# A change to a kernel

A Trainium2 kernel in raw Bass. Each change is traced through the code before it is run; then its result is given, and at the end why.

## The inputs

From the reference program:

~~~python
kernel_name = 'mk_vit_tower_d1_tok_img512_r4_4118a8'
~~~

The reference program's inputs, by name, type and shape:

~~~text
x: float32 [64, 3, 176, 208]
L0_tok_W: float32 [128, 768]
L0_tok_b: float32 [128]
L0_tok_cls_token: float32 [1, 1, 128]
L0_tok_pos_emb: float32 [1, 144, 1]
L0_attn_Wq: float32 [128, 128]
L0_attn_Wk: float32 [128, 128]
L0_attn_Wv: float32 [128, 128]
L0_attn_Wb: float32 [8, 128]
L0_attn_mixing: float32 [8, 128]
L0_attn_Wd: float32 [128, 128]
L0_attn_bd: float32 [128]
L0_ffn_gate_w: float32 [16, 128]
L0_ffn_expert_bias: float32 [16]
L0_ffn_shared_gate_up: float32 [256, 128]
L0_ffn_shared_down: float32 [128, 128]
L0_ffn_expert_gate_up: float32 [16, 256, 128]
L0_ffn_expert_down: float32 [16, 128, 128]
~~~

## The kernel

This version passes the check below. Parts that the changes do not touch are left out, as marked.

~~~python
from contextlib import ExitStack
import concourse.bass as bass
from concourse import mybir
F32 = mybir.dt.float32
F32R = mybir.dt.float32r
I32 = mybir.dt.int32
ALU = mybir.AluOpType
ACT = mybir.ActivationFunctionType
AX = mybir.AxisListType
D = 128
B = 64
NP = 143
L = NP + 1
T = B * L
PK = 6
IMG_LOAD = 2
H = 8
DH = D // H
PAIR = 2 * L
PAIRS = B // 2
HL = H * L
QT = HL // 128
SC = L // 2
TC = 512
TILES = T // TC
E = 16
NE = E + 1
TOPK = 3
EPS = 1e-5
LOWEST = -3.0e38
XN = 4
XC = 384
XT = XN * XC
XSTEPS = T // XT
def after(eng, sem, n):
    if not isinstance(n, int) or n > 0:
        eng.wait_ge(sem, n)
def norm_stage(nc, name, resid, xn, centre, mean_col, select, eye, eps, loads=()):
    N = 3
    Q = N * TC // 128
    STEPS = TILES // N
    with ExitStack() as ctx:
        def sb(what, shape, dt=F32):
            return ctx.enter_context(nc.sbuf_tensor(f"{name}_{what}", shape, dt))
        def sem(what):
            return ctx.enter_context(nc.semaphore(f"{name}_{what}"))
# ... lines 47 to 50 left out
        inv = sb("inv", [128, 128])
        inv_rows = sb("inv_rows", [128, 128])
        cen_ps = ctx.enter_context(nc.psum_tensor(f"{name}_cen_ps", [D, N, TC], F32))
        inv_ps = ctx.enter_context(nc.psum_tensor(f"{name}_inv_ps", [D, N, TC], F32))
        var_ps = ctx.enter_context(nc.psum_tensor(f"{name}_var_ps", [128, 512], F32))
        turn_ps = ctx.enter_context(nc.psum_tensor(f"{name}_turn_ps", [128, 512], F32))
        x_high, x_split, centred, squared = sem("x_high"), sem("x_split"), sem("centred"), sem("squared")
        var_ready, std_ready, inv_ready = sem("var_ready"), sem("std_ready"), sem("inv_ready")
        loaded = sem("loaded")
        turned, rows_ready, spread, normed = sem("turned"), sem("rows_ready"), sem("spread"), sem("normed")
        block = ctx.enter_context(nc.Block())
        def steps(eng, step):
            for i in range(2):
                step(i, i, False)
            with eng.Fori(1, STEPS // 2 - 1) as i:
                step(i * 2, 0, False)
                step(i * 2 + 1, 1, False)
            for i in range(STEPS - 2, STEPS):
                step(i, i % 2, i == STEPS - 1)
        @block.tensor
        def _(pe):
            def centring(i, k):
                pe.wait_ge(x_split, i * N + k + 1)
                after(pe, squared, (i - 1) * N + k + 1)
                pe.matmul(cen_ps[:, k, :], centre[:, :], x_hi[:, k, :], start=True, stop=False)
                pe.matmul(cen_ps[:, k, :], centre[:, :], x_lo[:, k, :], start=False, stop=True).then_inc(centred, 1)
            def step(i, par, last):
                after(pe, std_ready, i)
                for k in range(N):
                    pe.wait_ge(squared, i * N + k + 1)
                    for q in range(4 * k, 4 * k + 4):
                        mm = pe.matmul(var_ps[:, q:q + 1], sq[:, k, bass.ts(q % 4, 128)], mean_col[:, :],
                                       start=True, stop=True, skip_group_check=True)
                mm.then_inc(var_ready, 1)
                if not last:
                    centring(i + 1, 0)
                    centring(i + 1, 1)
                pe.wait_ge(inv_ready, i + 1)
                pe.transpose(turn_ps[:, 0:128], inv[:, :], eye[:, :]).then_inc(turned, 1)
                if not last:
                    centring(i + 1, 2)
                pe.wait_ge(rows_ready, i + 1)
                for k in range(N):
                    after(pe, normed, (i - 1) * N + k + 1)
                    for q in range(4 * k, 4 * k + 4):
                        mm = pe.matmul(inv_ps[:, k, bass.ts(q % 4, 128)], select[:, q, :], inv_rows[:, :],
                                       start=True, stop=True, skip_group_check=True)
                    mm.then_inc(spread, 1)
            for k in range(N):
                centring(0, k)
            steps(pe, step)
        @block.scalar
        def _(act):
            def step(i, par, last):
                for k in range(N):
                    act.wait_ge(centred, i * N + k + 1)
                    after(act, var_ready, i)
                    act.activation(sq[:, k, :], cen_ps[:, k, :], ACT.Square)
                    after(act, normed, (i - 2) * N + k + 1)
                    act.activation(cen[:, par, k, :], cen_ps[:, k, :], ACT.Copy).then_inc(squared, 1)
                act.wait_ge(var_ready, i + 1)
                after(act, inv_ready, i)
                act.activation(std[:, :], var_ps[:, 0:Q], ACT.Sqrt, bias=eps[:, 0:1]).then_inc(std_ready, 1)
            steps(act, step)
        @block.sync
        def _(sp):
            for dst, src in loads:
                sp.dma_start(dst, src).then_inc(loaded, 16)
            if loads:
                sp.wait_ge(loaded, 16 * len(loads))
        @block.gpsimd
        def _(pool):
            def low_parts(i):
                for k in range(N):
                    pool.wait_ge(x_high, i * N + k + 1)
                    pool.tensor_tensor(x_lo[:, k, :], resid[:, bass.ds(i * (N * TC) + k * TC, TC)],
                                       x_hi[:, k, :].bitcast(F32), ALU.subtract).then_inc(x_split, 1)
            low_parts(0)
            with pool.Fori(1, STEPS) as i:
                low_parts(i)
        @block.vector
        def _(dve):
            def high_parts(i):
                for k in range(N):
                    after(dve, centred, (i - 1) * N + k + 1)
                    dve.tensor_scalar(x_hi[:, k, :], resid[:, bass.ds(i * (N * TC) + k * TC, TC)], 1.0, None,
                                      ALU.mult).then_inc(x_high, 1)
            def step(i, par, last):
                dve.wait_ge(std_ready, i + 1)
                after(dve, turned, i)
                dve.reciprocal(inv[:, 0:Q], std[:, :]).then_inc(inv_ready, 1)
                dve.wait_ge(turned, i + 1)
                after(dve, spread, i * N)
                dve.tensor_copy(inv_rows[:, :], turn_ps[:, 0:128]).then_inc(rows_ready, 1)
                if not isinstance(i, int) or i < STEPS - 2:
                    high_parts(i + 2)
                for k in range(N):
                    dve.wait_ge(spread, i * N + k + 1)
                    dve.tensor_tensor(xn[:, bass.ds(i * (N * TC) + k * TC, TC)], cen[:, par, k, :],
                                      inv_ps[:, k, :], ALU.mult).then_inc(normed, 1)
            dve.memset(inv[:, Q:128], 0.0)
            high_parts(0)
            high_parts(1)
            steps(dve, step)
def tower(nc, xp, w_tok, cols, pos, wq, wk, wv_t, wd_t, gate_t, ebias, egu_t, ed_t, ident, centring, powers, out):
    LC = IMG_LOAD * NP
    outer = ExitStack()
    with outer:
        def sb(name, shape, dt=F32):
            return outer.enter_context(nc.sbuf_tensor(name, shape, dt))
        resid = sb("resid", [D, T])
        xn = sb("xn", [D, T])
        gu_hi = sb("gu_hi", [D, NE, 2 * D], F32R)
        gu_lo = sb("gu_lo", [D, NE, 2 * D], F32R)
        b_hi = sb("b_hi", [D, H, D], F32R)
        b_lo = sb("b_lo", [D, H, D], F32R)
        centre = sb("centre", [D, D], F32R)
        select = sb("select", [D, 12, D])
        mean_col = sb("mean_col", [D, 1])
        ones = sb("ones", [D, D])
        eps = sb("eps", [D, 1])
        eye = sb("eye", [D, D])
        wv_sb = sb("wv_sb", [D, D])
        wd_sb = sb("wd_sb", [D, D])
        gw_sb = sb("gw_sb", [D, E])
        eb_sb = sb("eb_sb", [128, E])
# ... lines 177 to 180 left out
        gates_dram = nc.dram_tensor("gates_dram", (XSTEPS, E, XT), F32, kind="Internal").ap()
        with ExitStack() as ctx:
            def sb2(name, shape, dt=F32):
                return ctx.enter_context(nc.sbuf_tensor(name, shape, dt))
            def sem(name):
                return ctx.enter_context(nc.semaphore(name))
# ... lines 187 to 193 left out
            emb_ps = ctx.enter_context(nc.psum_tensor("emb_ps", [D, 4, 512], F32))
            b_ps = ctx.enter_context(nc.psum_tensor("b_ps", [D, 2, 512], F32))
# ... lines 196 to 208 left out
            LOADS = B // IMG_LOAD
            @block.sync
            def _(sp):
                sp.dma_start(wt_sb[:, :, :], w_tok.rearrange("k p d -> p k d")).then_inc(wt_in, 16)
                sp.dma_start(col_sb[:, :], cols).then_inc(pos_in, 16)
                sp.dma_start(posb[:, :], pos.partition_broadcast(D)).then_inc(pos_in, 16)
                def load(i):
                    for s in range(4):
                        after(sp, mm_done, (i - 1) * 4 + s + 1)
                        sp.dma_start(patches[:, s, :, :],
                                     xp[bass.ds(i * 4 + s, 1)].rearrange("o p k n -> (o p) k n")).then_inc(load_in[s], 16)
                load(0)
                with sp.Fori(1, LOADS // 4) as i:
                    load(i)
            @block.scalar
            def _(act):
                act.dma_start(wq_sb[:, :], wq).then_inc(attn_in, 16)
                act.dma_start(wk_sb[:, :], wk).then_inc(attn_in, 16)
                act.dma_start(wv_sb[:, :], wv_t).then_inc(rest_in, 16)
                act.dma_start(wd_sb[:, :], wd_t).then_inc(rest_in, 16)
                act.dma_start(gw_sb[:, :], gate_t).then_inc(rest_in, 16)
                act.dma_start(eye[:, :], ident).then_inc(rest_in, 16)
                act.dma_start(centre_raw[:, :], centring).then_inc(rest_in, 16)
                act.dma_start(eb_sb[:, :], ebias.partition_broadcast(128)).then_inc(rest_in, 16)
                act.dma_start(pow_sb[:, :], powers).then_inc(rest_in, 16)
                for h in range(0, H, 4):
                    act.wait_ge(b_ready, h // 4 + 1)
                    act.activation(b_hi[:, h:h + 4, :], b_ps[:, h // 4, :].rearrange("p (a b) -> p a b", a=4),
                                   ACT.Copy).then_inc(b_high, 1)
                act.wait_ge(rest_in, 16 * 7)
                act.activation(centre[:, :], centre_raw[:, :], ACT.Copy)
                for q in range(12):
                    act.activation(select[:, q, :], eye[:, q:q + 1].broadcast_to([D, D]), ACT.Copy)
            @block.gpsimd
            def _(pool):
                pool.memset(mean_col[:, :], 1.0 / D)
                pool.memset(ones[:, :], 1.0)
                pool.memset(eps[:, :], EPS)
            @block.tensor
            def _(pe):
                for h in range(H):
                    pe.wait_ge(wkm_ready, h + 1)
                    mm = pe.matmul(b_ps[:, h // 4, bass.ts(h % 4, D)], wq_sb[:, :], wkm[:, h, :],
                                   start=True, stop=True, skip_group_check=True)
                    if h % 4 == 3:
                        mm.then_inc(b_ready, 1)
                pe.wait_ge(wt_in, 16)
                def step(i):
                    for s in range(4):
                        pe.wait_ge(load_in[s], i * 16 + 16)
                        after(pe, stored, (i - 1) * 4 + s + 1)
                        for k in range(PK):
                            mm = pe.matmul(emb_ps[:, s, 0:LC], wt_sb[:, k, :], patches[:, s, k, :],
                                           start=(k == 0), stop=(k == PK - 1))
                        mm.then_inc(mm_done, 1)
                step(0)
                with pe.Fori(1, LOADS // 4) as i:
                    step(i)
# ... lines 267 to 290 left out
        with ExitStack() as ctx:
            def sb3(name, shape, dt=F32):
                return ctx.enter_context(nc.sbuf_tensor(name, shape, dt))
            def sem(name):
                return ctx.enter_context(nc.semaphore(name))
# ... lines 296 to 306 left out
            ps = ctx.enter_context(nc.psum_tensor("attn_ps", [128, 8, 512], F32))
# ... lines 308 to 328 left out
            ORDER = [("s", 0, 0), ("s", 0, 1), ("s", 0, 2), ("y", 0), ("s", 1, 0), ("y", 1), ("y", 2), ("s", 1, 1),
# ... lines 330 to 332 left out
            Y_BY_VECTOR = [0, 1, 2, 3, 4, 6]
            ADD_AT = (0, 1)
            INVERT_AFTER = [("t", 0, 1), ("t", 0, 3)]
            T_BY_VECTOR = [(0, 0), (0, 1), (0, 3), (0, 5), (1, 1), (1, 3), (1, 5)]
# ... lines 337 to 356 left out
            def _(pool):
                def one_round(j, par):
                    if has(j, 0, PAIRS - 2):
                        low_part(j + 1)
                    if has(j, 0, PAIRS - 1):
                        for m in range(2):
                            pool.wait_ge(inv_ready, j * 2 + m + 1)
                            pool.tensor_tensor(probs[:, par, m, :, :], probs[:, par, m, :, :],
                                               inv_sum[:, par, m, :].unsqueeze(2).broadcast_to([128, QT, L]),
                                               ALU.mult).then_inc(probs_ready, 1)
                def low_part(j):
                    pool.wait_ge(x_high, j + 1)
                    pool.tensor_tensor(x_lo[:, :], x_st[:, :], x_hi[:, :].bitcast(F32),
                                       ALU.subtract).then_inc(split_done, 1)
                low_part(0)
                rounds(pool, one_round)
# ... lines 373 to 488 left out
            def _(dve):
                def copy_x(j):
                    src = xn[:, bass.ds(j * PAIR, PAIR)]
                    dve.tensor_scalar(x_st[:, :], src, 1.0, None, ALU.mult)
                    dve.tensor_scalar(x_hi[:, :], src, 1.0, None, ALU.mult).then_inc(x_high, 1)
                def store_v(j, par):
                    values = ps[0:SC, 6, :].rearrange("s (q j o c) -> s q j o c", q=4, j=4, o=2)
# ... lines 496 to 498 left out
                def add_output(j):
                    dve.wait_ge(o_ready, j + 1)
                    cols_ = resid[:, bass.ds(j * PAIR, PAIR)]
                    dve.scalar_tensor_tensor(cols_, ps[:, 7, 0:PAIR], col_sb[:, 2:3], cols_,
                                             ALU.add, ALU.add).then_inc(added, 1)
                def invert(j, par, m):
                    dve.wait_ge(exp_done, j * 2 + m + 1)
                    dve.reciprocal(inv_sum[:, par, m, :], row_sum[:, par, m, :]).then_inc(inv_ready, 1)
                def one_round(j, par):
                    if has(j, 0, PAIRS - 1):
# ... lines 509 to 514 left out
                    for what, *arg in ORDER:
                        if what == "s" and has(j, 0, PAIRS - 1):
# ... lines 517 to 520 left out
                            dve.tensor_reduce(neg_max[:, par, m, 3 * g:3 * g + 3],
                                              ps[:, 3 * m + g, 0:3 * L].rearrange("p (a l) -> p a l", a=3),
                                              AX.X, ALU.max, negate=True).then_inc(max_ready, 1)
                        store(dve, j, par, True, what, *arg)
                        if (what, *arg) in INVERT_AFTER and has(j, 0, PAIRS - 1):
# ... lines 526 to 534 left out
        down_hi = sb("down_hi", [D, NE, D], F32R)
        down_lo = sb("down_lo", [D, NE, D], F32R)
        raw = ExitStack()
        gu_raw = raw.enter_context(nc.sbuf_tensor("gu_raw", [D, NE, 2 * D], F32))
        down_raw = raw.enter_context(nc.sbuf_tensor("down_raw", [D, NE, D], F32))
        norm_stage(nc, "norm2", resid, xn, centre, mean_col, select, eye, eps,
                   [(gu_raw[:, :, :], egu_t), (down_raw[:, :, :], ed_t)])
        with ExitStack() as ctx:
            def sb4(name, shape, dt=F32):
                return ctx.enter_context(nc.sbuf_tensor(name, shape, dt))
            def sem(name):
                return ctx.enter_context(nc.semaphore(name))
            N = 3
            Q = N * TC // 128
            W = E + 8
            note = sb4("note", [D, 1])
            x_copy = sb4("x_copy", [D, N, TC])
# ... lines 552 to 557 left out
            counts = sb4("counts", [1, XSTEPS * Q * E])
            taken = sb4("taken", [1, XSTEPS, E])
# ... lines 560 to 567 left out
            tok_ps = ctx.enter_context(nc.psum_tensor("tok_ps", [128, 512], F32))
            gate_ps = ctx.enter_context(nc.psum_tensor("gate_ps", [E, N, TC], F32))
            count_ps = ctx.enter_context(nc.psum_tensor("count_ps", [128, 512], F32))
            count_ready = sem("count_ready")
            weights_high = sem("weights_high")
            x_copied = sem("x_copied")
            x_used = sem("x_used")
            aff_ready = sem("aff_ready")
            dve_step = sem("dve_step")
            gate_ready = sem("gate_ready")
            gate_turned = sem("gate_turned")
            gate_stored = sem("gate_stored")
            gate_out = sem("gate_out")
            counted = sem("counted")
            flagged = sem("flagged")
            block = ctx.enter_context(nc.Block())
            STEPS = TILES // N
            @block.tensor
            def _(pe):
                def logits(i):
                    after(pe, aff_ready, i)
                    for k in range(N):
                        pe.wait_ge(x_copied, i * N + k + 1)
                        for j in range(4):
                            mm = pe.matmul(tok_ps[:, bass.ts(4 * k + j, E)], x_copy[:, k, bass.ts(j, 128)], gw_sb[:, :],
                                           start=True, stop=True, skip_group_check=True)
                        mm.then_inc(x_used, 1)
                def turn_gates(i):
                    pe.wait_ge(gate_ready, i + 1)
                    pe.matmul(count_ps[0:1, 0:Q * E], ones[:, 0:1], chosen[:, :, :].rearrange("p q e -> p (q e)"),
                              start=True, stop=True).then_inc(count_ready, 1)
                    for k in range(N):
                        after(pe, gate_stored, (i - 1) * N + k + 1)
                        for j in range(4):
                            mm = pe.transpose(gate_ps[:, k, bass.ts(j, 128)], gate[:, 4 * k + j, :], eye[:, :])
                        mm.then_inc(gate_turned, 1)
                logits(0)
                logits(1)
                turn_gates(0)
                with pe.Fori(1, STEPS - 1) as i:
                    logits(i + 1)
                    turn_gates(i)
                turn_gates(STEPS - 1)
            @block.scalar
            def _(act):
                def affinities(i):
                    act.wait_ge(x_used, i * N + N)
                    after(act, gate_ready, i)
                    act.activation(aff[:, :, :], tok_ps[:, 0:Q * E].rearrange("p (q e) -> p q e", e=E),
                                   ACT.Sigmoid).then_inc(aff_ready, 1)
                def store_gates(i):
                    after(act, gate_out, i * 16)
                    for k in range(N):
                        act.wait_ge(gate_turned, i * N + k + 1)
                        act.activation(gate_t_sb[:, k, :], gate_ps[:, k, :], ACT.Identity).then_inc(gate_stored, 1)
                def copy_x(i):
                    after(act, x_used, i * N)
                    act.activation(note[:, :], eps[:, :], ACT.Copy)
                    for k in range(N):
                        act.activation(x_copy[:, k, :], xn[:, bass.ds(i * (N * TC) + k * TC, TC)],
                                       ACT.Copy).then_inc(x_copied, 1)
                copy_x(0)
                affinities(0)
                copy_x(1)
                affinities(1)
                copy_x(2)
                store_gates(0)
                with act.Fori(1, STEPS - 2) as i:
                    affinities(i + 1)
                    copy_x(i + 2)
                    store_gates(i)
                affinities(STEPS - 1)
                store_gates(STEPS - 2)
                store_gates(STEPS - 1)
            @block.gpsimd
            def _(pool):
                for e in range(NE):
                    pool.wait_ge(weights_high, e + 1)
                    pool.tensor_tensor(gu_lo[:, e, :], gu_raw[:, e, :], gu_hi[:, e, :].bitcast(F32), ALU.subtract)
                    pool.tensor_tensor(down_lo[:, e, :], down_raw[:, e, :], down_hi[:, e, :].bitcast(F32),
                                       ALU.subtract)
            @block.vector
            def _(dve):
                dve.memset(score[:, :, :], LOWEST)
                dve.memset(wanted[:, :, :], LOWEST).then_inc(dve_step, 1)
                for e in range(NE):
                    dve.tensor_scalar(gu_hi[:, e, :], gu_raw[:, e, :], 1.0, None, ALU.mult)
                    dve.tensor_scalar(down_hi[:, e, :], down_raw[:, e, :], 1.0, None,
                                      ALU.mult).then_inc(weights_high, 1)
                dve.wait_ge(dve_step, 1)
                CH = 8
                def keep_counts(i):
                    dve.wait_ge(count_ready, i + 1)
                    dve.tensor_scalar(counts[:, bass.ds(i * (Q * E), Q * E)],
                                      count_ps[0:1, 0:Q * E], 1.0, None, ALU.mult).then_inc(counted, 1)
                def step(i):
                    base = i * CH + 1
                    dve.wait_ge(aff_ready, i + 1)
                    dve.tensor_tensor(score[:, :, 0:E], aff[:, :, :],
                                      eb_sb[:, :].unsqueeze(1).broadcast_to([128, Q, E]), ALU.add).then_inc(dve_step, 1)
                    dve.wait_ge(dve_step, base + 1)
                    dve.memset(total_eps[:, :], 0.0)
                    for q in range(Q):
                        a = dve.max(top[:, q, :], score[:, q, 0:E])
                    a.then_inc(dve_step, 1)
                    dve.wait_ge(dve_step, base + 2)
                    dve.tensor_copy(wanted[:, :, 0:TOPK], top[:, :, 0:TOPK]).then_inc(dve_step, 1)
                    dve.wait_ge(dve_step, base + 3)
                    dve.memset(inv[:, :], 0.0)
                    for q in range(Q):
                        a = dve.match_replace(left[:, q, :], wanted[:, q, :], score[:, q, :], LOWEST)
                    a.then_inc(dve_step, 1)
                    if not isinstance(i, int) or i > 0:
                        keep_counts(i - 1)
                    dve.wait_ge(dve_step, base + 4)
                    dve.tensor_scalar(chosen[:, :, :], left[:, :, 0:E], LOWEST, None, ALU.is_le)
                    dve.scalar_tensor_tensor(picked[:, :, :], left[:, :, 0:E], LOWEST, aff[:, :, :],
                                             ALU.is_le, ALU.mult).then_inc(dve_step, 1)
                    dve.wait_ge(dve_step, base + 5)
                    dve.tensor_reduce(total[:, :], picked[:, :, :], AX.X, ALU.add).then_inc(dve_step, 1)
                    dve.wait_ge(dve_step, base + 6)
                    dve.tensor_scalar(total_eps[:, :], total[:, :], 1e-9, None, ALU.add).then_inc(dve_step, 1)
                    dve.wait_ge(dve_step, base + 7)
                    dve.reciprocal(inv[:, :], total_eps[:, :]).then_inc(dve_step, 1)
                    dve.wait_ge(dve_step, base + 8)
                    after(dve, gate_turned, i * N)
                    dve.tensor_tensor(gate[:, :, :], picked[:, :, :],
                                      inv[:, :].unsqueeze(2).broadcast_to([128, Q, E]), ALU.mult).then_inc(gate_ready, 1)
                step(0)
                with dve.Fori(1, STEPS) as i:
                    step(i)
                keep_counts(STEPS - 1)
                dve.wait_ge(counted, STEPS)
                dve.tensor_reduce(taken[:, :, :], counts[:, :].rearrange("o (s q e) -> o s e q", q=Q, e=E),
                                  AX.X, ALU.add).then_inc(flagged, 1)
                dve.wait_ge(flagged, 1)
                dve.scalar_tensor_tensor(bits[:, :, :], taken[:, :, :], 0.5,
                                         pow_sb[:, :].unsqueeze(1).broadcast_to([1, XSTEPS, E]),
                                         ALU.is_gt, ALU.mult).then_inc(flagged, 1)
                dve.wait_ge(flagged, 2)
                dve.tensor_reduce(bit_sum[:, :], bits[:, :, :], AX.X, ALU.add).then_inc(flagged, 1)
                dve.wait_ge(flagged, 3)
                dve.tensor_copy(active[:, :], bit_sum[:, :])
            @block.sync
            def _(sp):
                with sp.Fori(0, STEPS) as i:
                    sp.wait_ge(gate_stored, i * N + N)
                    sp.dma_start(gates_dram[bass.ds(i, 1)].rearrange("o e (k c) -> (o e) k c", k=N),
                                 gate_t_sb[:, :, :]).then_inc(gate_out, 16)
                sp.wait_ge(gate_out, STEPS * 16)
        raw.close()
        with ExitStack() as ctx:
            def sb5(name, shape, dt=F32):
                return ctx.enter_context(nc.sbuf_tensor(name, shape, dt))
            def sem(name):
                return ctx.enter_context(nc.semaphore(name))
# ... lines 724 to 734 left out
            g_ps = ctx.enter_context(nc.psum_tensor("g_ps", [D, 2, 512], F32))
            u_ps = ctx.enter_context(nc.psum_tensor("u_ps", [D, 2, 512], F32))
            acc_ps = ctx.enter_context(nc.psum_tensor("acc_ps", [D, XN, 512], F32))
# ... lines 738 to 753 left out
            block = ctx.enter_context(nc.Block())
            def over_steps(eng, eng_name, shared_unit, routed_unit, counters, closing=lambda i: None):
                used = eng.alloc_register(f"{eng_name}_used")
                def load_used(i):
# ... lines 758 to 790 left out
            def _(sp):
                routed = sp.alloc_register("sp_routed")
                buf = sp.alloc_register("sp_buf")
                sp.reg_mov(routed, 0)
                sp.reg_mov(buf, 0)
                def load_gates(i, e):
                    r, b = sp.snap(routed), sp.snap(buf)
                    sp.wait_ge(gates_free, r + 1)
                    for half in range(2):
                        part = bass.ts(half, XT // 2)
                        sp.wait_ge(gates_in[half], r * 16 + 16)
                        sp.dma_start(gates[:, bass.ds(b + half * (XT // 2), XT // 2)],
                                     gates_dram[bass.ds(i, 1), e - 1, part].partition_broadcast(D)
                                     ).then_inc(gates_in[half], 16)
                    sp.reg_sub(buf, XT, buf)
                over_steps(sp, "sp", lambda i: None, load_gates, [(routed, 0, 1)])
# ... lines 807 to 970 left out
def kernel(**inputs):
# ... lines 972 to 1000 left out
    for name, v in laid.items():
        arrays[name] = np.ascontiguousarray(v)
        args.append(nc.dram_tensor(name, arrays[name].shape, F32, kind="ExternalInput").ap())
    out = nc.dram_tensor("out", (D, T), F32, kind="ExternalOutput").ap()
# ... lines 1005 to 1008 left out
~~~

## The check

Each version is built for the chip and then run in the instruction-level simulator with its race detector on. The run must end, and the outputs must be finite and agree with the reference within bounds. A version can fail by a data race, a semaphore race, a deadlock, NaN or inf, wrong values, a read of memory that it has not written, or a refusal by the build. The simulator fills memory that was never written with NaN and refuses most reads of bytes that still belong to an earlier tile.

## Change 1, to the kernel above

~~~diff
--- before.py
+++ after.py
@@ -1,4 +1,5 @@
 from contextlib import ExitStack
+from types import SimpleNamespace
 import concourse.bass as bass
 from concourse import mybir
 F32 = mybir.dt.float32
@@ -35,7 +36,7 @@
 def after(eng, sem, n):
     if not isinstance(n, int) or n > 0:
         eng.wait_ge(sem, n)
-def norm_stage(nc, name, resid, xn, centre, mean_col, select, eye, eps, loads=()):
+def norm_stage(nc, name, resid, xn, centre, mean_col, select, eye, eps, beside=None):
     N = 3
     Q = N * TC // 128
     STEPS = TILES // N
@@ -53,11 +54,11 @@
         cen_ps = ctx.enter_context(nc.psum_tensor(f"{name}_cen_ps", [D, N, TC], F32))
         inv_ps = ctx.enter_context(nc.psum_tensor(f"{name}_inv_ps", [D, N, TC], F32))
         var_ps = ctx.enter_context(nc.psum_tensor(f"{name}_var_ps", [128, 512], F32))
-        turn_ps = ctx.enter_context(nc.psum_tensor(f"{name}_turn_ps", [128, 512], F32))
         x_high, x_split, centred, squared = sem("x_high"), sem("x_split"), sem("centred"), sem("squared")
         var_ready, std_ready, inv_ready = sem("var_ready"), sem("std_ready"), sem("inv_ready")
-        loaded = sem("loaded")
         turned, rows_ready, spread, normed = sem("turned"), sem("rows_ready"), sem("spread"), sem("normed")
+        if beside:
+            beside = beside(ctx, var_ps, normed)
         block = ctx.enter_context(nc.Block())
         def steps(eng, step):
             for i in range(2):
@@ -86,7 +87,9 @@
                     centring(i + 1, 0)
                     centring(i + 1, 1)
                 pe.wait_ge(inv_ready, i + 1)
-                pe.transpose(turn_ps[:, 0:128], inv[:, :], eye[:, :]).then_inc(turned, 1)
+                pe.transpose(var_ps[:, 128:256], inv[:, :], eye[:, :]).then_inc(turned, 1)
+                if beside:
+                    beside.pe(pe, i)
                 if not last:
                     centring(i + 1, 2)
                 pe.wait_ge(rows_ready, i + 1)
@@ -96,9 +99,16 @@
                         mm = pe.matmul(inv_ps[:, k, bass.ts(q % 4, 128)], select[:, q, :], inv_rows[:, :],
                                        start=True, stop=True, skip_group_check=True)
                     mm.then_inc(spread, 1)
+                    if beside:
+                        beside.pe_late(pe, i, k)
             for k in range(N):
                 centring(0, k)
             steps(pe, step)
+            if beside:
+                for i in (STEPS, STEPS + 1):
+                    beside.pe(pe, i)
+                    for k in range(N):
+                        beside.pe_late(pe, i, k)
         @block.scalar
         def _(act):
             def step(i, par, last):
@@ -111,13 +121,18 @@
                 act.wait_ge(var_ready, i + 1)
                 after(act, inv_ready, i)
                 act.activation(std[:, :], var_ps[:, 0:Q], ACT.Sqrt, bias=eps[:, 0:1]).then_inc(std_ready, 1)
+                if beside:
+                    beside.act(act, i)
+            if beside:
+                beside.act_start(act)
             steps(act, step)
-        @block.sync
-        def _(sp):
-            for dst, src in loads:
-                sp.dma_start(dst, src).then_inc(loaded, 16)
-            if loads:
-                sp.wait_ge(loaded, 16 * len(loads))
+            if beside:
+                for i in (STEPS, STEPS + 1):
+                    beside.act(act, i)
+        if beside:
+            @block.sync
+            def _(sp):
+                beside.sync(sp)
         @block.gpsimd
         def _(pool):
             def low_parts(i):
@@ -126,8 +141,12 @@
                     pool.tensor_tensor(x_lo[:, k, :], resid[:, bass.ds(i * (N * TC) + k * TC, TC)],
                                        x_hi[:, k, :].bitcast(F32), ALU.subtract).then_inc(x_split, 1)
             low_parts(0)
+            if beside:
+                beside.pool(pool, 0)
             with pool.Fori(1, STEPS) as i:
                 low_parts(i)
+                if beside:
+                    beside.pool(pool, i)
         @block.vector
         def _(dve):
             def high_parts(i):
@@ -136,22 +155,36 @@
                     dve.tensor_scalar(x_hi[:, k, :], resid[:, bass.ds(i * (N * TC) + k * TC, TC)], 1.0, None,
                                       ALU.mult).then_inc(x_high, 1)
             def step(i, par, last):
+                if beside:
+                    beside.dve_first(dve, i)
                 dve.wait_ge(std_ready, i + 1)
                 after(dve, turned, i)
                 dve.reciprocal(inv[:, 0:Q], std[:, :]).then_inc(inv_ready, 1)
                 dve.wait_ge(turned, i + 1)
                 after(dve, spread, i * N)
-                dve.tensor_copy(inv_rows[:, :], turn_ps[:, 0:128]).then_inc(rows_ready, 1)
+                dve.tensor_copy(inv_rows[:, :], var_ps[:, 128:256]).then_inc(rows_ready, 1)
                 if not isinstance(i, int) or i < STEPS - 2:
                     high_parts(i + 2)
+                if beside:
+                    beside.dve_second(dve, i)
                 for k in range(N):
                     dve.wait_ge(spread, i * N + k + 1)
                     dve.tensor_tensor(xn[:, bass.ds(i * (N * TC) + k * TC, TC)], cen[:, par, k, :],
                                       inv_ps[:, k, :], ALU.mult).then_inc(normed, 1)
+                if beside:
+                    beside.dve_last(dve, i)
             dve.memset(inv[:, Q:128], 0.0)
             high_parts(0)
             high_parts(1)
+            if beside:
+                beside.dve_start(dve)
             steps(dve, step)
+            if beside:
+                for i in (STEPS, STEPS + 1):
+                    beside.dve_first(dve, i)
+                    beside.dve_second(dve, i)
+                    beside.dve_last(dve, i)
+                beside.dve_end(dve)
 def tower(nc, xp, w_tok, cols, pos, wq, wk, wv_t, wd_t, gate_t, ebias, egu_t, ed_t, ident, centring, powers, out):
     LC = IMG_LOAD * NP
     outer = ExitStack()
@@ -162,8 +195,6 @@
         xn = sb("xn", [D, T])
         gu_hi = sb("gu_hi", [D, NE, 2 * D], F32R)
         gu_lo = sb("gu_lo", [D, NE, 2 * D], F32R)
-        b_hi = sb("b_hi", [D, H, D], F32R)
-        b_lo = sb("b_lo", [D, H, D], F32R)
         centre = sb("centre", [D, D], F32R)
         select = sb("select", [D, 12, D])
         mean_col = sb("mean_col", [D, 1])
@@ -178,6 +209,9 @@
         wb4 = sb("wb4", [D, H])
         pow_sb = sb("pow_sb", [1, E])
         active = sb("active", [1, XSTEPS], I32)
+        until_attention = ExitStack()
+        b_hi = until_attention.enter_context(nc.sbuf_tensor("b_hi", [D, H, D], F32R))
+        b_lo = until_attention.enter_context(nc.sbuf_tensor("b_lo", [D, H, D], F32R))
         gates_dram = nc.dram_tensor("gates_dram", (XSTEPS, E, XT), F32, kind="Internal").ap()
         with ExitStack() as ctx:
             def sb2(name, shape, dt=F32):
@@ -532,14 +566,13 @@
                     store_y(dve, 0, h)
                 rounds(dve, one_round)
                 add_output(PAIRS - 1)
+        until_attention.close()
         down_hi = sb("down_hi", [D, NE, D], F32R)
         down_lo = sb("down_lo", [D, NE, D], F32R)
         raw = ExitStack()
         gu_raw = raw.enter_context(nc.sbuf_tensor("gu_raw", [D, NE, 2 * D], F32))
         down_raw = raw.enter_context(nc.sbuf_tensor("down_raw", [D, NE, D], F32))
-        norm_stage(nc, "norm2", resid, xn, centre, mean_col, select, eye, eps,
-                   [(gu_raw[:, :, :], egu_t), (down_raw[:, :, :], ed_t)])
-        with ExitStack() as ctx:
+        def route(ctx, misc_ps, normed):
             def sb4(name, shape, dt=F32):
                 return ctx.enter_context(nc.sbuf_tensor(name, shape, dt))
             def sem(name):
@@ -547,16 +580,18 @@
             N = 3
             Q = N * TC // 128
             W = E + 8
+            STEPS = TILES // N
+            CH = 8
+            x_copy = sb4("x_copy", [D, N, TC])
             note = sb4("note", [D, 1])
-            x_copy = sb4("x_copy", [D, N, TC])
+            start_note = sb4("route_start", [D, 1])
             aff = sb4("aff", [128, Q, E])
             score = sb4("score", [128, Q, W])
             top = sb4("top", [128, Q, 8])
             wanted = sb4("wanted", [128, Q, 8])
             left = sb4("left", [128, Q, W])
             chosen = sb4("chosen", [128, Q, E])
-            counts = sb4("counts", [1, XSTEPS * Q * E])
-            taken = sb4("taken", [1, XSTEPS, E])
+            counts = sb4("counts", [1, XSTEPS * E])
             bits = sb4("bits", [1, XSTEPS, E])
             bit_sum = sb4("bit_sum", [1, XSTEPS])
             picked = sb4("picked", [128, Q, E])
@@ -565,156 +600,146 @@
             inv = sb4("inv", [128, Q])
             gate = sb4("gate", [128, Q, E])
             gate_t_sb = sb4("gate_t_sb", [E, N, TC])
-            tok_ps = ctx.enter_context(nc.psum_tensor("tok_ps", [128, 512], F32))
-            gate_ps = ctx.enter_context(nc.psum_tensor("gate_ps", [E, N, TC], F32))
-            count_ps = ctx.enter_context(nc.psum_tensor("count_ps", [128, 512], F32))
-            count_ready = sem("count_ready")
-            weights_high = sem("weights_high")
+            gate_ps = ctx.enter_context(nc.psum_tensor("gate_ps", [E, TC], F32))
+            tok_ps = misc_ps[:, 256:256 + Q * E]
+            count_ps = misc_ps[0:1, 256 + Q * E:256 + Q * E + E]
+            raw_in = sem("raw_in")
+            weight_high = sem("weight_high")
             x_copied = sem("x_copied")
             x_used = sem("x_used")
             aff_ready = sem("aff_ready")
             dve_step = sem("dve_step")
             gate_ready = sem("gate_ready")
+            count_ready = sem("count_ready")
+            counted = sem("counted")
+            flagged = sem("flagged")
             gate_turned = sem("gate_turned")
             gate_stored = sem("gate_stored")
             gate_out = sem("gate_out")
-            counted = sem("counted")
-            flagged = sem("flagged")
-            block = ctx.enter_context(nc.Block())
-            STEPS = TILES // N
-            @block.tensor
-            def _(pe):
-                def logits(i):
-                    after(pe, aff_ready, i)
-                    for k in range(N):
-                        pe.wait_ge(x_copied, i * N + k + 1)
-                        for j in range(4):
-                            mm = pe.matmul(tok_ps[:, bass.ts(4 * k + j, E)], x_copy[:, k, bass.ts(j, 128)], gw_sb[:, :],
-                                           start=True, stop=True, skip_group_check=True)
-                        mm.then_inc(x_used, 1)
-                def turn_gates(i):
-                    pe.wait_ge(gate_ready, i + 1)
-                    pe.matmul(count_ps[0:1, 0:Q * E], ones[:, 0:1], chosen[:, :, :].rearrange("p q e -> p (q e)"),
-                              start=True, stop=True).then_inc(count_ready, 1)
-                    for k in range(N):
-                        after(pe, gate_stored, (i - 1) * N + k + 1)
-                        for j in range(4):
-                            mm = pe.transpose(gate_ps[:, k, bass.ts(j, 128)], gate[:, 4 * k + j, :], eye[:, :])
-                        mm.then_inc(gate_turned, 1)
-                logits(0)
-                logits(1)
-                turn_gates(0)
-                with pe.Fori(1, STEPS - 1) as i:
-                    logits(i + 1)
-                    turn_gates(i)
-                turn_gates(STEPS - 1)
-            @block.scalar
-            def _(act):
-                def affinities(i):
-                    act.wait_ge(x_used, i * N + N)
-                    after(act, gate_ready, i)
-                    act.activation(aff[:, :, :], tok_ps[:, 0:Q * E].rearrange("p (q e) -> p q e", e=E),
-                                   ACT.Sigmoid).then_inc(aff_ready, 1)
-                def store_gates(i):
-                    after(act, gate_out, i * 16)
-                    for k in range(N):
-                        act.wait_ge(gate_turned, i * N + k + 1)
-                        act.activation(gate_t_sb[:, k, :], gate_ps[:, k, :], ACT.Identity).then_inc(gate_stored, 1)
-                def copy_x(i):
-                    after(act, x_used, i * N)
+            def within(i, lo):
+                return not isinstance(i, int) or 0 <= i - lo < STEPS
+            def pe_logits(pe, i):
+                if not within(i, 1):
+                    return
+                after(pe, aff_ready, i - 1)
+                for k in range(N):
+                    pe.wait_ge(x_copied, (i - 1) * N + k + 1)
+                    for j in range(4):
+                        mm = pe.matmul(tok_ps[:, bass.ts(4 * k + j, E)], x_copy[:, k, bass.ts(j, 128)], gw_sb[:, :],
+                                       start=True, stop=True, skip_group_check=True)
+                    mm.then_inc(x_used, 1)
+            def pe_turn_gates(pe, i, k):
+                if not within(i, 2):
+                    return
+                if k == 0:
+                    pe.wait_ge(gate_ready, i - 1)
+                    for q in range(Q):
+                        mm = pe.matmul(count_ps, ones[:, 0:1], chosen[:, q, :], start=(q == 0), stop=(q == Q - 1),
+                                       skip_group_check=True)
+                    mm.then_inc(count_ready, 1)
+                pe.wait_ge(gate_stored, (i - 2) * N + k + 1)
+                for j in range(4):
+                    mm = pe.transpose(gate_ps[:, bass.ts(j, 128)], gate[:, 4 * k + j, :], eye[:, :])
+                mm.then_inc(gate_turned, 1)
+            def act_start(act):
+                act.activation(note[:, :], eps[:, :], ACT.Copy).then_inc(gate_stored, 1)
+            def act_step(act, i):
+                if within(i, 1):
+                    act.wait_ge(normed, i * N)
+                    after(act, x_used, (i - 1) * N)
                     act.activation(note[:, :], eps[:, :], ACT.Copy)
                     for k in range(N):
-                        act.activation(x_copy[:, k, :], xn[:, bass.ds(i * (N * TC) + k * TC, TC)],
+                        act.activation(x_copy[:, k, :], xn[:, bass.ds((i - 1) * (N * TC) + k * TC, TC)],
                                        ACT.Copy).then_inc(x_copied, 1)
-                copy_x(0)
-                affinities(0)
-                copy_x(1)
-                affinities(1)
-                copy_x(2)
-                store_gates(0)
-                with act.Fori(1, STEPS - 2) as i:
-                    affinities(i + 1)
-                    copy_x(i + 2)
-                    store_gates(i)
-                affinities(STEPS - 1)
-                store_gates(STEPS - 2)
-                store_gates(STEPS - 1)
-            @block.gpsimd
-            def _(pool):
-                for e in range(NE):
-                    pool.wait_ge(weights_high, e + 1)
-                    pool.tensor_tensor(gu_lo[:, e, :], gu_raw[:, e, :], gu_hi[:, e, :].bitcast(F32), ALU.subtract)
-                    pool.tensor_tensor(down_lo[:, e, :], down_raw[:, e, :], down_hi[:, e, :].bitcast(F32),
-                                       ALU.subtract)
-            @block.vector
-            def _(dve):
+                    act.wait_ge(x_used, i * N)
+                    after(act, gate_ready, i - 1)
+                    act.activation(aff[:, :, :], tok_ps.rearrange("p (q e) -> p q e", e=E),
+                                   ACT.Sigmoid).then_inc(aff_ready, 1)
+                if within(i, 2):
+                    act.wait_ge(gate_out, (i - 1) * 16)
+                    for k in range(N):
+                        act.wait_ge(gate_turned, (i - 2) * N + k + 1)
+                        act.activation(gate_t_sb[:, k, :], gate_ps[:, :], ACT.Identity).then_inc(gate_stored, 1)
+            def pool_step(pool, i):
+                if isinstance(i, int):
+                    pool.memset(start_note[:, :], 0.0).then_inc(gate_out, 16)
+                    pool.wait_ge(raw_in, 32)
+                for m in range(2 if isinstance(i, int) else 3):
+                    e = m if isinstance(i, int) else i * 3 - 1 + m
+                    for width, src, hi, lo in ((2 * D, gu_raw, gu_hi, gu_lo), (D, down_raw, down_hi, down_lo)):
+                        cols_ = bass.ds(e * width, width)
+                        src, hi, lo = (t[:, :, :].rearrange("d e c -> d (e c)")[:, cols_] for t in (src, hi, lo))
+                        pool.tensor_tensor(hi, src, ones[:, 0:1].broadcast_to([D, width]),
+                                           ALU.mult).then_inc(weight_high, 1)
+                        pool.wait_ge(weight_high, e * 2 + (1 if width == 2 * D else 2))
+                        pool.tensor_tensor(lo, src, hi.bitcast(F32), ALU.subtract)
+            def dve_start(dve):
                 dve.memset(score[:, :, :], LOWEST)
                 dve.memset(wanted[:, :, :], LOWEST).then_inc(dve_step, 1)
-                for e in range(NE):
-                    dve.tensor_scalar(gu_hi[:, e, :], gu_raw[:, e, :], 1.0, None, ALU.mult)
-                    dve.tensor_scalar(down_hi[:, e, :], down_raw[:, e, :], 1.0, None,
-                                      ALU.mult).then_inc(weights_high, 1)
                 dve.wait_ge(dve_step, 1)
-                CH = 8
-                def keep_counts(i):
-                    dve.wait_ge(count_ready, i + 1)
-                    dve.tensor_scalar(counts[:, bass.ds(i * (Q * E), Q * E)],
-                                      count_ps[0:1, 0:Q * E], 1.0, None, ALU.mult).then_inc(counted, 1)
-                def step(i):
-                    base = i * CH + 1
-                    dve.wait_ge(aff_ready, i + 1)
-                    dve.tensor_tensor(score[:, :, 0:E], aff[:, :, :],
-                                      eb_sb[:, :].unsqueeze(1).broadcast_to([128, Q, E]), ALU.add).then_inc(dve_step, 1)
-                    dve.wait_ge(dve_step, base + 1)
-                    dve.memset(total_eps[:, :], 0.0)
-                    for q in range(Q):
-                        a = dve.max(top[:, q, :], score[:, q, 0:E])
-                    a.then_inc(dve_step, 1)
-                    dve.wait_ge(dve_step, base + 2)
-                    dve.tensor_copy(wanted[:, :, 0:TOPK], top[:, :, 0:TOPK]).then_inc(dve_step, 1)
-                    dve.wait_ge(dve_step, base + 3)
-                    dve.memset(inv[:, :], 0.0)
-                    for q in range(Q):
-                        a = dve.match_replace(left[:, q, :], wanted[:, q, :], score[:, q, :], LOWEST)
-                    a.then_inc(dve_step, 1)
-                    if not isinstance(i, int) or i > 0:
-                        keep_counts(i - 1)
-                    dve.wait_ge(dve_step, base + 4)
-                    dve.tensor_scalar(chosen[:, :, :], left[:, :, 0:E], LOWEST, None, ALU.is_le)
-                    dve.scalar_tensor_tensor(picked[:, :, :], left[:, :, 0:E], LOWEST, aff[:, :, :],
-                                             ALU.is_le, ALU.mult).then_inc(dve_step, 1)
-                    dve.wait_ge(dve_step, base + 5)
-                    dve.tensor_reduce(total[:, :], picked[:, :, :], AX.X, ALU.add).then_inc(dve_step, 1)
-                    dve.wait_ge(dve_step, base + 6)
-                    dve.tensor_scalar(total_eps[:, :], total[:, :], 1e-9, None, ALU.add).then_inc(dve_step, 1)
-                    dve.wait_ge(dve_step, base + 7)
-                    dve.reciprocal(inv[:, :], total_eps[:, :]).then_inc(dve_step, 1)
-                    dve.wait_ge(dve_step, base + 8)
-                    after(dve, gate_turned, i * N)
-                    dve.tensor_tensor(gate[:, :, :], picked[:, :, :],
-                                      inv[:, :].unsqueeze(2).broadcast_to([128, Q, E]), ALU.mult).then_inc(gate_ready, 1)
-                step(0)
-                with dve.Fori(1, STEPS) as i:
-                    step(i)
-                keep_counts(STEPS - 1)
+            def dve_top(dve, i):
+                if not within(i, 2):
+                    return
+                base = (i - 2) * CH + 1
+                dve.wait_ge(aff_ready, i - 1)
+                dve.tensor_tensor(score[:, :, 0:E], aff[:, :, :],
+                                  eb_sb[:, :].unsqueeze(1).broadcast_to([128, Q, E]), ALU.add).then_inc(dve_step, 1)
+                dve.wait_ge(dve_step, base + 1)
+                dve.memset(total_eps[:, :], 0.0)
+                for q in range(Q):
+                    a = dve.max(top[:, q, :], score[:, q, 0:E])
+                a.then_inc(dve_step, 1)
+                dve.wait_ge(dve_step, base + 2)
+                dve.tensor_copy(wanted[:, :, 0:TOPK], top[:, :, 0:TOPK]).then_inc(dve_step, 1)
+            def dve_gates(dve, i):
+                if not within(i, 2):
+                    return
+                base = (i - 2) * CH + 1
+                dve.wait_ge(dve_step, base + 3)
+                dve.memset(inv[:, :], 0.0)
+                for q in range(Q):
+                    a = dve.match_replace(left[:, q, :], wanted[:, q, :], score[:, q, :], LOWEST)
+                a.then_inc(dve_step, 1)
+                dve.wait_ge(dve_step, base + 4)
+                dve.tensor_scalar(chosen[:, :, :], left[:, :, 0:E], LOWEST, None, ALU.is_le)
+                dve.scalar_tensor_tensor(picked[:, :, :], left[:, :, 0:E], LOWEST, aff[:, :, :],
+                                         ALU.is_le, ALU.mult).then_inc(dve_step, 1)
+                dve.wait_ge(dve_step, base + 5)
+                dve.tensor_reduce(total[:, :], picked[:, :, :], AX.X, ALU.add).then_inc(dve_step, 1)
+                dve.wait_ge(dve_step, base + 6)
+                dve.tensor_scalar(total_eps[:, :], total[:, :], 1e-9, None, ALU.add).then_inc(dve_step, 1)
+                dve.wait_ge(dve_step, base + 7)
+                dve.reciprocal(inv[:, :], total_eps[:, :]).then_inc(dve_step, 1)
+                dve.wait_ge(dve_step, base + 8)
+                dve.wait_ge(gate_stored, (i - 2) * N + 1)
+                dve.tensor_tensor(gate[:, :, :], picked[:, :, :],
+                                  inv[:, :].unsqueeze(2).broadcast_to([128, Q, E]), ALU.mult).then_inc(gate_ready, 1)
+            def dve_counts(dve, i):
+                if within(i, 2):
+                    dve.wait_ge(count_ready, i - 1)
+                    dve.tensor_scalar(counts[:, bass.ds((i - 2) * E, E)], count_ps, 1.0, None,
+                                      ALU.mult).then_inc(counted, 1)
+            def dve_flags(dve):
                 dve.wait_ge(counted, STEPS)
-                dve.tensor_reduce(taken[:, :, :], counts[:, :].rearrange("o (s q e) -> o s e q", q=Q, e=E),
-                                  AX.X, ALU.add).then_inc(flagged, 1)
-                dve.wait_ge(flagged, 1)
-                dve.scalar_tensor_tensor(bits[:, :, :], taken[:, :, :], 0.5,
+                dve.scalar_tensor_tensor(bits[:, :, :], counts[:, :].rearrange("o (s e) -> o s e", e=E), 0.5,
                                          pow_sb[:, :].unsqueeze(1).broadcast_to([1, XSTEPS, E]),
                                          ALU.is_gt, ALU.mult).then_inc(flagged, 1)
+                dve.wait_ge(flagged, 1)
+                dve.tensor_reduce(bit_sum[:, :], bits[:, :, :], AX.X, ALU.add).then_inc(flagged, 1)
                 dve.wait_ge(flagged, 2)
-                dve.tensor_reduce(bit_sum[:, :], bits[:, :, :], AX.X, ALU.add).then_inc(flagged, 1)
-                dve.wait_ge(flagged, 3)
                 dve.tensor_copy(active[:, :], bit_sum[:, :])
-            @block.sync
-            def _(sp):
+            def sync(sp):
+                sp.dma_start(gu_raw[:, :, :], egu_t).then_inc(raw_in, 16)
+                sp.dma_start(down_raw[:, :, :], ed_t).then_inc(raw_in, 16)
                 with sp.Fori(0, STEPS) as i:
-                    sp.wait_ge(gate_stored, i * N + N)
+                    sp.wait_ge(gate_stored, i * N + N + 1)
                     sp.dma_start(gates_dram[bass.ds(i, 1)].rearrange("o e (k c) -> (o e) k c", k=N),
                                  gate_t_sb[:, :, :]).then_inc(gate_out, 16)
-                sp.wait_ge(gate_out, STEPS * 16)
+                sp.wait_ge(gate_out, STEPS * 16 + 16)
+            return SimpleNamespace(pe=pe_logits, pe_late=pe_turn_gates, act_start=act_start, act=act_step,
+                                   pool=pool_step, dve_start=dve_start, dve_first=dve_top, dve_second=dve_gates,
+                                   dve_last=dve_counts, dve_end=dve_flags, sync=sync)
+        norm_stage(nc, "norm2", resid, xn, centre, mean_col, select, eye, eps, route)
         raw.close()
         with ExitStack() as ctx:
             def sb5(name, shape, dt=F32):
~~~

### Trace

1. The diff, hunk by hunk.
 - Import of `SimpleNamespace`; `norm_stage` takes `beside` in place of `loads`.
 - `turn_ps` goes. The transpose now lands in `var_ps[:, 128:256]`, one bank with the variances in columns 0:12. The `loaded` semaphore goes.
 - Hooks are added in the PE, ACT, Pool, DVE and SP streams, with two tail trips 6 and 7.
 - `b_hi`/`b_lo` move to `until_attention`, closed before `down_hi`.
 - The routing stage becomes `route`. `tok_ps` is columns 256:448 of the `var_ps` bank, `count_ps` is row 0, columns 448:464 of the same bank, and `gate_ps` is one bank.
 - Counting accumulates 12 matmuls. `gate_stored` and `gate_out` start with a dummy increment. The weight split moves to Pool.

2. Constants and trips. T = 64·144 = 9216, TILES = 18, STEPS = 6, XSTEPS = 6, Q = 12. `steps` runs 0, 1 static, one loop trip i = 1 giving 2 and 3, then 4, 5; the tail gives 6, 7. `within(i, 1)` admits 1..6 and `within(i, 2)` admits 2..7, so six batches each. Values 2 and 3 lie in both ranges. Pool's e is 0, 1, then 3i-1+m for i = 1..5, that is 2..16: all 17 matrices.

3. PSUM space. 3 + 3 + 1 + 1 = 8 banks. In the shared bank, 256 + 192 = 448 and 448 + 16 = 464, below 512.

4. SBUF in bytes per partition, nearly full.
 - `resid`+`xn` 73728; `gu_hi`+`gu_lo` 34816; `centre` 512, `select` 6144; four 128-column matrices 2048. Running: 117248. Small constants 332: 117580.
 - `down_*` 17408, raw buffers 26112: 161100.
 - In norm2, lines 47 to 50 are omitted; if `x_hi`, `x_lo`, `sq` and `cen` have the shapes their uses show, 18432 + 12288, plus `std` 48 and 1024: 192892.
 - Route: 6144 + 8 + 768 + 1152 + 384 + 384 + 1152 + 768 + 384 + 384 + 24 + 768 + 144 + 768 + 6144 = 19376: 212268.
 - The usable space is about 208 KiB. It fits by under 1 KiB, padding of small tensors aside. Releasing 8192 bytes of `b_hi`/`b_lo` is what makes it fit, and they are the top of the stack when closed.

5. Could the two dummy increments let a wait pass on the wrong increment? `act_start` is ACT's first instruction and raises `gate_stored` to 1. PE's first wait is 1 and SP's first is 4 = 1 + three stores. ACT's first store waits `gate_out` 16; the first DMA needs `gate_stored` 4, hence those stores, so only the Pool memset can supply that 16. Batch 1 waits 32, after DMA 0. No ambiguity.

6. Pool operands are all SBUF. `hi` is written with `weight_high`, and the wait at 2e+1 or 2e+2 precedes the read of `hi`. `ones` was filled in the first stage, and `raw_in` 32 precedes the raw reads. `low_parts` of a later trip only queues behind this work.

7. Is there a wait cycle? Take i = 2. ACT copies after `normed` 6, which DVE gives at the end of step 1. PE logits follow. DVE's `dve_first(2)` needs `aff_ready` 1, from ACT's hook 1. DVE then needs `std_ready` 3, `turned` 3, and gives `rows_ready` 3; `dve_second(2)` needs `gate_stored` 1. PE's `pe_late(2, 0)` gets `gate_ready` 1; ACT stores after `gate_turned`. At i = 7 the last batch waits for 16..18 stores, all supplied. No cycle appears.

8. Bytes. `chosen` is rewritten in `dve_second(i)` after `dve_last(i-1)` waited for the previous count. `gate` is rewritten after all earlier stores, which follow the transposes. `x_copy` is rewritten after `x_used` (i-1)·3. `aff` is rewritten after `gate_ready` i-1. The bytes are guarded.

9. Accumulation. Each `start=True` clears the written-bits of the whole bank. The count group issues its 12 matmuls with none between, and MATMULs complete in program order. Its partial sum is not cut.

10. Now the bank as a unit. The Trainium skill's PSUM page states that two different engines on one bank and quadrant collide even at disjoint columns, and that guarding must be by bank × quadrant. So who orders accesses to `var_ps`? For `norm1`, with no hook: variance write, ACT `Sqrt`, transpose after `inv_ready`, DVE copy, and PE's next variance after `rows_ready`. That chain is closed.

11. Norm2, middle trip i = 3, the transposed rows. PE issues `pe.transpose(var_ps[:, 128:256], ...)`, `turned` becomes 4, and the next call is `beside.pe(pe, i)`. Its waits are `aff_ready` 2 and `x_copied` 7, 8, 9. DVE, on `turned` 4, runs `dve.tensor_copy(inv_rows[:, :], var_ps[:, 128:256])`. Does a logits wait include `rows_ready` 4? No: `pe.wait_ge(rows_ready, i + 1)` stands after the logits. Does `x_copied` imply the copy? ACT raises it after `normed` 9, from step 2, and its own `Sqrt`; neither depends on the copy. PE may write columns 256:448 while DVE reads 128:256 of the same bank, on all four quadrants.

12. Same trip, the counts. ACT does `after(act, gate_ready, i - 1)` with value 2, then `Sigmoid` reads `tok_ps`. PE's `pe_late(3, 0)` does `pe.wait_ge(gate_ready, i - 1)`, also 2, then writes `count_ps`. One increment releases both. Is the sigmoid before the count by another route? That needs PE to wait, itself or through another engine, for `aff_ready` 3 or a later increment of ACT before the count, and it waits for neither there. Is the count before the sigmoid? ACT waits for no `count_ready`. Row 0 lies in quadrant 0, which the sigmoid also reads: a second unordered pair.

13. A third place: `dve_counts(3)` reads `count_ps` after `normed` 12, while PE may start step 4's variance writes. PE waits for `std_ready` 4 and `squared` 13; ACT's copy into `cen` that gives `squared` 13 waits for `normed` 7 there, and its hook before it for `normed` 9 and `gate_turned` 6. None follows the DVE read of `count_ps`. Unordered too.

14. First trips: at i = 0 no logits run. At i = 1 the pair of step 11 already exists, with logits of batch 0 against the copy of rows 1. It is the first fault in program order.

15. Weighing. Space, semaphores, progress and values close on the printed lines. The bank shared by variances, turned rows, logits and counts has PE writes unordered with DVE and ACT reads; the pair in step 12 is released by one increment, so overlap is likely as well as possible. The bytes are disjoint, so only a check by bank sees it, which leaves room for a pass. The forecast is a PSUM bank conflict in norm2.

Verdict before the run: it fails with a data race (chance of passing: 36 in 100).

### Result

The version failed with a data race.

~~~text
PsumBankConflict: PSUM bank conflict (core 0): DVE READ(norm2_var_ps) and the earlier PE WRITE(norm2_var_ps) both use PSUM bank 6, partitions 0-31, and nothing orders them: the earlier instruction is PE instruction #4131 and engine DVE is only synchronized with PE instructions through #4120.
Prior Instruction I-2840 :  PE Matmult out=[dt.float32@norm2_var_ps_set+416:[[512, 128], [1, 16]]] in=[dt.float32@gw_sb_set:[[16, 128], [1, 16]], dt.float32@x_copy_set+1280:[[1536, 128], [1, 128]]] start_tensor_calc=True stop_tensor_calc=True tile_size=(128, 128) tile_position=(0, 0) 
Current Instruction I-3708 : DVE TensorCopy wait:S[norm2_spread]>=3 out=[dt.float32@norm2_inv_rows_set:[[128, 128], [1, 128]]] in=[dt.float32@norm2_var_ps_set+128:[[512, 128], [1, 128]]]  update:S[norm2_rows_ready]++1
~~~

## Trying a fix

Steps 11 and 14 found it: offset 416 is 256 + 10·16, a batch 0 logits matmul (k 2, j 2); `norm2_spread` >= 3 marks DVE's copy in step 1. The patch supplies that order, and mends the pairs of steps 12 and 13 in the same bank.

~~~diff
--- before.py
+++ after.py
@@ -90,4 +90,5 @@
                 pe.transpose(var_ps[:, 128:256], inv[:, :], eye[:, :]).then_inc(turned, 1)
                 if beside:
+                    pe.wait_ge(rows_ready, i + 1)
                     beside.pe(pe, i)
                 if not last:
@@ -634,4 +635,6 @@
                 if k == 0:
                     pe.wait_ge(gate_ready, i - 1)
+                    if within(i, 1):
+                        pe.wait_ge(aff_ready, i)
                     for q in range(Q):
                         mm = pe.matmul(count_ps, ones[:, 0:1], chosen[:, q, :], start=(q == 0), stop=(q == Q - 1),
@@ -642,4 +645,6 @@
                     mm = pe.transpose(gate_ps[:, bass.ts(j, 128)], gate[:, 4 * k + j, :], eye[:, :])
                 mm.then_inc(gate_turned, 1)
+                if k == N - 1:
+                    pe.wait_ge(counted, i - 1)
             def act_start(act):
                 act.activation(note[:, :], eps[:, :], ACT.Copy).then_inc(gate_stored, 1)
~~~

Logits now follow the row copy, counts follow the sigmoid, and the next variances follow DVE's read of `count_ps`; ACT and DVE reads are then ordered through PE. The risk is a deadlock. `aff_ready` i needs only logits already issued and `gate_ready` i - 1; trip 7 skips that wait, since the count ends at 6. `counted` i - 1 needs `spread` and `count_ready` increments already issued. No space changes. A fault in unprinted lines remains possible. Chance of passing: 87 in 100.

The patched version passed the check.

The run confirms that the three waits together pass and build; none was tested alone, and nothing ran on a chip. They cure the fault by ordering the bank's users, and keep the shared bank. They give up the overlap of logits, and of `centring(i + 1, 2)` on another bank, with DVE's row copy. The forecast's "needs only logits already issued and `gate_ready` i - 1" leaves unsaid that the sigmoid also follows `normed` i·3 and, up to trip 5, `Sqrt` i; the logits of trip i already follow both.

## Why change 1 failed

The deciding rule, in the message and on the Trainium skill's PSUM page, is order by bank and quadrant, not by byte. Before the change, `turn_ps` was a bank of its own and the logits ran in a later stage. A chip would be harmed where the accesses overlap: the page says `PSUM_COLLISION`, status 1004, and mostly wrong data for the reader (not run).

The trace in hindsight. The forecast of the trace was right, and the message shows the pair at the trip that step 14 gave.

Two false steps. The first is step 7, "waits for 16..18 stores". `gate_stored` 16..18 includes the dummy increment, so these are 15..17 stores; the finding of no cycle is unaffected. The second is in step 9: by the PSUM page a `start=True` matmul clears the bits of the bank only on the quadrants that it writes, which for the counts is quadrant 0; the finding that the partial sum is not cut stands. Step 4 rested partly on left-out lines, as it said.

The result shows that the build accepted the space. The pairs of steps 12 and 13 are not named by the message but hold in the code. The patched version orders both: the count matmuls wait for `aff_ready`, and the last `pe_late` of a trip waits for `counted` before the next variances.

To carry over. When a change packs several users into one PSUM bank, list every pair of engines on that bank and quadrant and find the wait that orders it, even at disjoint columns. Look first at work inserted between a PE write and the wait for its reader.
